# A change to a kernel

A Trainium2 kernel in Tile. Each change is traced through the code before it is run; then its result is given, and at the end why.

## The inputs

From the reference program:

~~~python
kernel_name = 'mk_adaln_ffn_d1_seqx_r2_eb3615'
_drawn_inputs = setup_inputs
def setup_inputs(seed: int=0):
    np.random.seed(seed)
    _w = jnp.asarray
    def _rec_inputs():
        import jax
        import jax.numpy as jnp
        _rk = jax.random.key(seed)
        x = -0.0003929 + 0.9999 * jax.random.normal(jax.random.fold_in(_rk, 1), (4, 1024, 512), jnp.float32)
        _lenS = 1024 - jax.random.randint(jax.random.fold_in(_rk, 7), (4,), 0, max(1, 1024 // 4) + 1, jnp.int32)
        _lenS2 = 1024 - jax.random.randint(jax.random.fold_in(_rk, 8), (4,), 0, max(1, 1024 // 4) + 1, jnp.int32)
        itok_B_0_63 = jax.random.randint(jax.random.fold_in(_rk, 11), (4,), 0, 64, jnp.int32)
        return (x, itok_B_0_63)
    x, itok_B_0_63 = _rec_inputs()
    def _L0_cond_setup():
        import jax, jax.numpy as jnp
        import numpy as np
        NUM_CATEGORIES = 64
        INPUT_DIM = 512
        HIDDEN_DIM = 512
        B = 128
        S = 64
        key = jax.random.key(seed)
        kx, kc, kw = jax.random.split(key, 3)
        x = jax.random.normal(kx, (B, S, INPUT_DIM), dtype=jnp.float32)
        cat_ids = jax.random.randint(kc, (B,), 0, NUM_CATEGORIES, dtype=jnp.int32)
        W = 0.02 * jax.random.normal(kw, (NUM_CATEGORIES, INPUT_DIM, HIDDEN_DIM), dtype=jnp.float32)
        b = jnp.zeros((NUM_CATEGORIES, HIDDEN_DIM), dtype=jnp.float32)
        return {'x': x, 'cat_ids': cat_ids, 'W': W, 'b': b}
    _L0_cond_all = _L0_cond_setup()
    _L0_cond_in = {k: v for k, v in _L0_cond_all.items() if k in ('W', 'b')}
    del _L0_cond_all
    def _L0_ffn_setup():
        import math
        import jax, jax.numpy as jnp
        import numpy as np
        B, S, D, F, E = (8, 1024, 512, 2048, 8)
        CAPACITY_FACTOR = 1.0
        key = jax.random.key(seed)
        k1, k2, k3, k4 = jax.random.split(key, 4)
        x = jax.random.normal(k1, (B, S, D), dtype=jnp.float32)
        Wr = jax.random.normal(k2, (D, E), dtype=jnp.float32) * (1.0 / math.sqrt(D))
        W1 = jax.random.normal(k3, (E, D, F), dtype=jnp.float32) * (1.0 / math.sqrt(D))
        W2 = jax.random.normal(k4, (E, F, D), dtype=jnp.float32) * (1.0 / math.sqrt(F))
        return {'x': x, 'Wr': Wr, 'W1': W1, 'W2': W2}
    _L0_ffn_all = _L0_ffn_setup()
    _L0_ffn_in = {k: v for k, v in _L0_ffn_all.items() if k in ('Wr', 'W1', 'W2')}
    del _L0_ffn_all
    return {'x': x, 'itok_B_0_63': itok_B_0_63, 'L0_cond_W': _L0_cond_in['W'], 'L0_cond_b': _L0_cond_in['b'], 'L0_ffn_Wr': _L0_ffn_in['Wr'], 'L0_ffn_W1': _L0_ffn_in['W1'], 'L0_ffn_W2': _L0_ffn_in['W2']}
def setup_inputs(seed=0):
    import zlib
    import numpy as np
    out = dict(_drawn_inputs(seed))
    spreads = {'L0_cond_b': (0.0, 0.1)}
    factors = {}
    for name, (base, spread) in spreads.items():
        noise = np.random.default_rng([zlib.crc32(name.encode()), seed]).standard_normal(out[name].shape)
        drawn = base * np.exp(spread * noise) if base else spread * noise
        out[name] = jnp.asarray(drawn.astype(out[name].dtype))
    for name, factor in factors.items():
        out[name] = (out[name] * factor).astype(out[name].dtype)
    return out
~~~

## The kernel

This version passes the check below.

~~~python
from contextlib import ExitStack
import concourse.bass as bass
import concourse.tile as tile
from concourse import mybir
from concourse.masks import make_identity, make_upper_triangular
from concourse._compat import with_exitstack
F32 = mybir.dt.float32
I32 = mybir.dt.int32
AF = mybir.ActivationFunctionType
ALU = mybir.AluOpType
AX = mybir.AxisListType
PSUM = bass.MemoryType.PSUM
DRAM = bass.MemoryType.DRAM
P = 128
FAR = 8192.0
@with_exitstack
def kernel_body(
    ctx: ExitStack,
    tc: tile.TileContext,
    x: bass.AP,
    cat: bass.AP,
    cond_w: bass.AP,
    cond_b: bass.AP,
    wr: bass.AP,
    w1: bass.AP,
    w2: bass.AP,
    out: bass.AP,
):
    nc = tc.nc
    B, S, D = x.shape
    NCAT = cond_w.shape[0]
    E, _, F = w1.shape
    T = B * S
    CAP = -(-T // E)
    KC = D // P
    NT = T // P
    GT = S // P
    XT = 4
    CT = XT * P
    HT = CT // 2
    SC = CAP // P
    HK = KC // 2
    HC = SC // 2
    HD = D // 2
    HB = 2
    NG = F // (2 * HB * P)
    W1G = 3
    NS = E * SC
    Q = 32
    ROW = 2
    xf = x.rearrange("b s d -> (b s) d")
    of = out.rearrange("b s d -> (b s) d")
    const = ctx.enter_context(tc.tile_pool(name="const", bufs=1))
    dram = ctx.enter_context(tc.tile_pool(name="dram", bufs=1, space=DRAM))
    w1p = ctx.enter_context(tc.tile_pool(name="w1p", bufs=W1G))
    xg = ctx.enter_context(tc.tile_pool(name="xg", bufs=SC))
    def keep_warm(pool, n):
        ps = pool.tile([P, D], F32, tag="t", name="ps_idle")
        for _ in range(n):
            nc.tensor.matmul(ps, lhsT=idle[:, 0:P], rhs=idle, start=True, stop=True)
    latest = [None]
    def behind(f, *at):
        with tc.issue_after(latest[0].ins):
            f(*at)
    def unordered(group, ins):
        tc.declare_no_dep(ins.ins, group=group, reason="distinct rows")
        tc.add_to_no_dep_group(group, ins.ins)
    cat_sb = const.tile([1, B], I32, name="cat_sb")
    nc.sync.dma_start(out=cat_sb, in_=cat.unsqueeze(0))
    ident = const.tile([P, P], F32, name="ident")
    make_identity(nc, ident)
    idle = const.tile([P, D], F32, name="idle")
    nc.vector.memset(idle, 0.0)
    wr_sb = const.tile([P, KC, Q], F32, name="wr_sb")
    nc.vector.memset(wr_sb, 0.0)
    nc.scalar.dma_start(
        out=wr_sb[:, :, 0:E], in_=wr.rearrange("(kc p) e -> p kc e", p=P)
    )
    zeros = const.tile([P, T * ROW // P], F32, name="zeros")
    nc.vector.memset(zeros, 0.0)
    slots = dram.tile([T, ROW], F32, name="slots")
    nc.scalar.dma_start(out=slots.rearrange("(p s) r -> p (s r)", p=P), in_=zeros)
    before = const.tile([P, P], F32, name="before")
    make_upper_triangular(nc, before, diag=False)
    ones = const.tile([P, P], F32, name="ones")
    nc.gpsimd.memset(ones, 1.0)
    def counted(name, shape, pattern, base=0, per_partition=0):
        whole = const.tile(shape, I32, name=f"{name}_i")
        nc.gpsimd.iota(whole, pattern=pattern, base=base, channel_multiplier=per_partition)
        real = const.tile(shape, F32, name=name)
        nc.vector.tensor_copy(real, whole)
        return real
    near = counted("near", [P, NT], [[P, NT]], base=-int(FAR), per_partition=1)
    first = counted("first", [P, E], [[-1, E]], base=E)
    carry = const.tile([P, E], F32, name="carry")
    nc.vector.memset(carry, 0.0)
    wrc = [const.tile([P, KC, Q], F32, name=f"wrc_{b}") for b in range(B)]
    for t in wrc:
        nc.vector.memset(t, 0.0)
    xc_dram = dram.tile([T, D], F32, name="xc_dram")
    table = const.tile([P, E, SC, ROW], F32, name="table")
    src_row = const.tile([P, NS], I32, name="src_row")
    dst_row = const.tile([P, NS], I32, name="dst_row")
    BANK = {1: "x", 2: "z", 3: "y", 4: "x", 5: "y", 6: "x", 7: "x"}
    OPENS = (1, 2, 5)
    LAST = {"x": 4, "y": 3, "z": 2}
    banks = {}
    def bank(pool, key, k, shape, name, bufs):
        tag = BANK[k]
        if k in OPENS:
            at = "_".join(str(n) for n in key)
            banks[key, tag] = pool.tile(shape, F32, tag=tag, bufs=bufs, name=f"{name}{tag}_{at}")
        return banks[key, tag]
    def sums(eng, a11, a12, a21, a22, s1, s2, s4):
        eng.tensor_tensor(s1, a21, a22, ALU.add)
        eng.tensor_tensor(a21, a11, a21, ALU.subtract)
        eng.tensor_tensor(s2, s1, a11, ALU.subtract)
        eng.tensor_tensor(s4, a12, s2, ALU.subtract)
    def differences(eng, b11, b12, b21, b22, t1, t2, t4):
        eng.tensor_tensor(t1, b12, b11, ALU.subtract)
        eng.tensor_tensor(b12, b22, b12, ALU.subtract)
        eng.tensor_tensor(t2, b22, t1, ALU.subtract)
        eng.tensor_tensor(t4, b21, t2, ALU.subtract)
    w1s, w2s = {}, {}
    def load_w1(e, g):
        t = w1p.tile([P, 7, HK, HB * P], F32, tag="w1", name=f"w1_{e}_{g}")
        for half in range(2):
            f = half * F // 2 + g * HB * P
            nc.sync.dma_start(
                out=t[:, 2 * half : 2 * half + 2, :, :].rearrange("p a k f -> p (a k) f"),
                in_=w1[e, :, f : f + HB * P].rearrange("(k p) f -> p k f", p=P),
            )
        w1s[e, g] = t
    def sum_w1(e, g):
        sums(nc.vector, *(w1s[e, g][:, k, :, :] for k in range(7)))
    with (
        tc.tile_pool(name="xin", bufs=3) as xin,
        tc.tile_pool(name="cw", bufs=2) as cwp,
        tc.tile_pool(name="wt", bufs=1) as wtp,
        tc.tile_pool(name="xt", bufs=4) as xtp,
        tc.tile_pool(name="xs", bufs=2) as xsp,
        tc.tile_pool(name="rt", bufs=2) as rt,
        tc.tile_pool(name="parts", bufs=1) as parts,
        tc.tile_pool(name="xco", bufs=1) as xco,
        tc.tile_pool(name="ps_l", bufs=1, space=PSUM) as ps_l,
        tc.tile_pool(name="ps_t", bufs=2, space=PSUM) as ps_t,
        tc.tile_pool(name="ps_x", bufs=1, space=PSUM) as ps_x,
    ):
        cond, xrows, xT, xS, wT, logits, routed = {}, {}, {}, {}, {}, {}, {}
        def load_batch(b):
            n = nc.sync.value_load(cat_sb[0:1, b : b + 1], min_val=0, max_val=NCAT - 1)
            w = cwp.tile([P, KC, D], F32, tag="cw", bufs=3, name=f"cw_{b}")
            nc.sync.dma_start(
                out=w,
                in_=cond_w[bass.ds(n, 1), :, :].rearrange("o (kc p) h -> p (o kc) h", p=P),
            )
            bias = cwp.tile([P, D], F32, tag="cb", bufs=3, name=f"cb_{b}")
            nc.sync.dma_start(
                out=bias, in_=cond_b[bass.ds(n, 1), :].to_broadcast([P, D])
            )
            bias_t = cwp.tile([P, KC], F32, tag="cbt", bufs=3, name=f"cbt_{b}")
            nc.sync.dma_start(
                out=bias_t, in_=cond_b[bass.ds(n, 1), :].rearrange("o (kc p) -> p (o kc)", p=P)
            )
            b11, b12, b21, b22 = (
                w[:, i * HK : (i + 1) * HK, j * HD : (j + 1) * HD]
                for i in range(2)
                for j in range(2)
            )
            wd = cwp.tile([P, 4, HK, HD], F32, tag="wd", name=f"wd_{b}")
            t1, t2, t3, t4 = (wd[:, k, :, :] for k in range(4))
            later_sums[b] = (b11, b12, b21, b22, t1, t2, t3, t4)
            cond[b] = (w, bias, bias_t, {1: b11, 2: b21, 3: b22, 4: t4, 5: t1, 6: t2, 7: t3})
        later_sums = {}
        def sum_w(b):
            b11, b12, b21, b22, t1, t2, t3, t4 = later_sums.pop(b)
            nc.vector.tensor_tensor(t1, b12, b11, ALU.subtract)
            nc.vector.tensor_tensor(t2, b22, t1, ALU.subtract)
            nc.vector.tensor_tensor(t3, b22, b12, ALU.subtract)
            nc.vector.tensor_tensor(t4, b21, t2, ALU.subtract)
        def load_x(c):
            t = xin.tile([P, XT, D], F32, tag="x", name=f"x_{c}")
            nc.sync.dma_start(
                out=t,
                in_=xf[c * CT : (c + 1) * CT, :].rearrange("(j p) d -> p j d", p=P),
            )
            xrows[c] = t
        def transpose_x(b, i):
            c, j = b * 2 + i // XT, i % XT
            if j == 0:
                xT[c] = xtp.tile([P, KC, CT], F32, tag="xT", name=f"xT_{c}")
            ps = ps_t.tile([P, KC, P], F32, tag="t", name=f"ps_xT_{c}_{j}")
            for kc in range(KC):
                nc.tensor.transpose(ps[:, kc, :], xrows[c][:, j, kc * P : (kc + 1) * P], ident)
            nc.scalar.copy(xT[c][:, :, j * P : (j + 1) * P], ps)
            if j == XT - 1:
                a11, a12, a21, a22 = (
                    xT[c][:, k * HK : (k + 1) * HK, half * HT : (half + 1) * HT]
                    for half in range(2)
                    for k in range(2)
                )
                t = xsp.tile([P, 4, HK, HT], F32, tag="xs", name=f"xs_{c}")
                s1, s2, s3, s4 = (t[:, k, :, :] for k in range(4))
                nc.vector.tensor_tensor(s1, a21, a22, ALU.add)
                nc.vector.tensor_tensor(s2, s1, a11, ALU.subtract)
                nc.vector.tensor_tensor(s3, a11, a21, ALU.subtract)
                nc.vector.tensor_tensor(s4, a12, s2, ALU.subtract)
                xS[c] = {1: a11, 2: a12, 3: s4, 4: a22, 5: s1, 6: s2, 7: s3}
        def transpose_w(b, hc):
            if hc == 0:
                wT[b] = wtp.tile([P, KC, D], F32, tag="wT", name=f"wT_{b}")
            ps = ps_t.tile([P, KC, P], F32, tag="t", name=f"ps_wT_{b}_{hc}")
            for kc in range(KC):
                nc.tensor.transpose(
                    ps[:, kc, :], cond[b][0][:, kc, hc * P : (hc + 1) * P], ident
                )
            nc.scalar.copy(wT[b][:, hc, :].rearrange("p (k n) -> p k n", n=P), ps)
        sums_of = {}
        def through(b):
            ps = ps_l.tile([P, D], F32, tag="m", name=f"ps_wr_{b}")
            for hc in range(KC):
                nc.tensor.matmul(
                    ps[hc * Q : (hc + 1) * Q, :],
                    lhsT=wr_sb[:, hc, :],
                    rhs=wT[b][:, hc, :],
                    start=True,
                    stop=True,
                )
            part = parts.tile([P, D], F32, tag="part", bufs=2, name=f"part_w_{b}")
            nc.scalar.copy(part, ps)
            ps = ps_l.tile([P, 1], F32, tag="n", name=f"ps_off_{b}")
            for hc in range(KC):
                nc.tensor.matmul(
                    ps[hc * Q : (hc + 1) * Q, :],
                    lhsT=wr_sb[:, hc, :],
                    rhs=cond[b][2][:, hc : hc + 1],
                    start=True,
                    stop=True,
                )
            off = rt.tile([P, 1], F32, tag="off", name=f"off_{b}")
            nc.vector.tensor_copy(off, ps)
            sums_of[b] = (part, off)
        def summed(into, part, name):
            n = D // P
            ps = ps_l.tile([P, n, P], F32, tag="n", name=name)
            for j in range(n):
                nc.tensor.transpose(ps[:, j, :], part[:, j * P : (j + 1) * P], ident)
            nc.vector.tensor_reduce(
                into, ps.rearrange("p j (g q) -> p j q g", q=Q)[:, :, 0:E, :], AX.X, ALU.add
            )
        def through_summed(b):
            summed(wrc[b][:, :, 0:E], sums_of[b][0], f"ps_wrT_{b}")
        def router(b, half):
            c = b * 2 + half
            ps = ps_l.tile([P, CT], F32, tag="m", name=f"ps_lT_{c}")
            for kc in range(KC):
                nc.tensor.matmul(
                    ps[kc * Q : (kc + 1) * Q, :],
                    lhsT=wrc[b][:, kc, :],
                    rhs=xT[c][:, kc, :],
                    start=True,
                    stop=True,
                )
            part = parts.tile([P, CT], F32, tag="part", bufs=2, name=f"part_{c}")
            nc.scalar.activation(part, ps, AF.Identity, bias=sums_of[b][1])
            logits[c] = part
        def router_summed(b, half):
            if half == 0:
                logits[b, "all"] = rt.tile([P, GT, E], F32, tag="lg", name=f"lg_{b}")
            lg = logits[b, "all"]
            c = b * 2 + half
            summed(lg[:, half * XT : (half + 1) * XT, :], logits.pop(c), f"ps_l_{c}")
        def over_experts(ap):
            return ap.unsqueeze(2).to_broadcast([P, GT, E])
        def choose(b):
            lg = logits.pop((b, "all"))
            top = rt.tile([P, GT], F32, tag="top", name=f"top_{b}")
            nc.vector.tensor_reduce(top, lg, AX.X, ALU.max)
            won = rt.tile([P, GT, E], F32, tag="won", name=f"won_{b}")
            nc.vector.tensor_tensor(won, lg, over_experts(top), ALU.is_equal)
            nc.vector.tensor_tensor(
                won, won, first.unsqueeze(1).to_broadcast([P, GT, E]), ALU.mult
            )
            best = rt.tile([P, GT], F32, tag="best", name=f"best_{b}")
            nc.vector.tensor_reduce(best, won, AX.X, ALU.max)
            hot = rt.tile([P, GT, E], F32, tag="hot", name=f"hot_{b}")
            nc.vector.tensor_tensor(hot, won, over_experts(best), ALU.is_equal)
            past = rt.tile([P, GT, E], F32, tag="past", name=f"past_{b}")
            nc.vector.tensor_copy(past[:, 0, :], carry)
            for j in range(1, GT):
                nc.vector.tensor_tensor(
                    past[:, j, :], past[:, j - 1, :], hot[:, j - 1, :], ALU.add
                )
            nc.vector.tensor_tensor(carry, past[:, GT - 1, :], hot[:, GT - 1, :], ALU.add)
            ex = rt.tile([P, GT, E], F32, tag="ex", name=f"ex_{b}")
            nc.vector.tensor_tensor(ex, lg, over_experts(top), ALU.subtract)
            nc.scalar.activation(ex, ex, AF.Exp)
            total = rt.tile([P, GT], F32, tag="total", name=f"total_{b}")
            nc.vector.tensor_reduce(total, ex, AX.X, ALU.add)
            row = rt.tile([P, GT, ROW], F32, tag="row", bufs=B, name=f"row_{b}")
            nc.vector.reciprocal(row[:, :, 0], total)
            nc.vector.tensor_copy(row[:, :, 1], near[:, b * GT : (b + 1) * GT])
            routed[b] = (hot, past, best, row)
        def rank(b):
            hot, past, best, row = routed.pop(b)
            rk = ps_l.tile([P, GT, E], F32, tag="n", name=f"rk_{b}")
            nc.tensor.matmul(rk, lhsT=before, rhs=hot, start=True, stop=False)
            nc.tensor.matmul(rk, lhsT=ones, rhs=past, start=False, stop=True)
            own = rt.tile([P, GT, E], F32, tag="own", name=f"own_{b}")
            nc.vector.tensor_tensor(own, rk, hot, ALU.mult)
            r = rt.tile([P, GT], F32, tag="r", name=f"r_{b}")
            nc.vector.tensor_reduce(r, own, AX.X, ALU.add)
            over = rt.tile([P, GT], F32, tag="over", name=f"over_{b}")
            nc.vector.tensor_scalar(over, r, float(CAP), FAR, ALU.is_ge, ALU.mult)
            at = rt.tile([P, GT], F32, tag="at", name=f"at_{b}")
            nc.vector.scalar_tensor_tensor(at, best, -float(CAP), r, ALU.mult, ALU.add)
            dest = rt.tile([P, GT], I32, tag="dest", bufs=B, name=f"dest_{b}")
            nc.vector.scalar_tensor_tensor(dest, at, float(E * CAP), over, ALU.add, ALU.add)
            for j in range(GT):
                unordered(
                    "slots",
                    nc.gpsimd.indirect_dma_start(
                        out=slots,
                        out_offset=bass.IndirectOffsetOnAxis(ap=dest[:, j : j + 1], axis=0),
                        in_=row[:, j, :],
                        in_offset=None,
                        bounds_check=T - 1,
                        oob_is_err=False,
                    ),
                )
        def linear(b, g, k):
            key = ("lin", b, g)
            c = b * 2 + g
            ps = bank(ps_x, key, k, [P, 2, HD], "xc", bufs=2 if BANK[k] == "x" else 1)
            _, bias, _, right = cond[b]
            for j in range(2):
                for kc in range(HK):
                    nc.tensor.matmul(
                        ps[:, j, :],
                        lhsT=xS[c][k][:, kc, j * P : (j + 1) * P],
                        rhs=right[k][:, kc, :],
                        start=(k in OPENS and j == 0 and kc == 0),
                        stop=(k == LAST[BANK[k]] and j == 1 and kc == HK - 1),
                        skip_group_check=True,
                    )
            def plus_bias(into, half):
                nc.vector.tensor_tensor(
                    into,
                    ps,
                    bias[:, half * HD : (half + 1) * HD].unsqueeze(1).to_broadcast([P, 2, HD]),
                    ALU.add,
                )
            def block(i, j):
                return xco.tile([P, 2, HD], F32, tag=f"c{i}{j}", name=f"xc{i}{j}_{c}")
            def done(t, i, j):
                at = c * CT + i * HT
                nc.sync.dma_start(
                    out=xc_dram[at : at + HT, j * HD : (j + 1) * HD].rearrange(
                        "(j p) d -> p j d", p=P
                    ),
                    in_=t,
                )
            if k in (1, 6, 7):
                banks[key, k] = parts.tile([P, 2, HD], F32, tag=f"s{k}", name=f"s{k}_{b}_{g}")
                plus_bias(banks[key, k], 0 if k == 1 else 1)
            if k in (2, 3):
                t = block(0, int(k == 3))
                latest[0] = nc.vector.tensor_tensor(
                    t, ps, banks.pop((key, 1 if k == 2 else 6)), ALU.add
                )
                done(t, 0, int(k == 3))
            if k == 7:
                t = block(1, 1)
                nc.vector.tensor_tensor(t, banks[key, "y"], banks.pop((key, 7)), ALU.add)
                done(t, 1, 1)
            if k == 4:
                t = block(1, 0)
                plus_bias(t, 0)
                done(t, 1, 0)
        ORDER = (
            [(0, k) for k in (1, 2, 6, 5, 7)]
            + [(1, 1), (0, 4), (0, 3)]
            + [(1, k) for k in (6, 5, 7, 2, 4, 3)]
        )
        X, WT, WM, WS = transpose_x, transpose_w, through, through_summed
        R, RS = router, router_summed
        beside = {
            (0, 0): [(sum_w, 0), (WM, 0)],
            (0, 1): [(X, 0, 4), (X, 0, 5), (WS, 0)],
            (0, 2): [(X, 0, 6), (X, 0, 7), (R, 0, 0)],
            (0, 3): [(WT, 1, 0)],
            (0, 4): [(WT, 1, 1), (RS, 0, 0)],
            (0, 5): [(WT, 1, 2), (R, 0, 1)],
            (0, 6): [(WT, 1, 3)],
            (0, 7): [(X, 1, 0), (WM, 1), (RS, 0, 1), (choose, 0)],
            (0, 8): [(X, 1, 1), (behind, sum_w, 1)],
            (0, 9): [(X, 1, 2), (WS, 1)],
            (0, 10): [(X, 1, 3)],
            (0, 11): [(X, 1, 4), (R, 1, 0)],
            (0, 12): [(X, 1, 5), (rank, 0)],
            (0, 13): [(X, 1, 6), (X, 1, 7), (RS, 1, 0)],
            (1, 0): [(R, 1, 1), (WT, 2, 0)],
            (1, 1): [(WT, 2, 1)],
            (1, 2): [(RS, 1, 1), (choose, 1), (WT, 2, 2)],
            (1, 3): [(WT, 2, 3)],
            (1, 4): [(X, 2, 0), (WM, 2)],
            (1, 5): [(X, 2, 1), (rank, 1)],
            (1, 6): [(X, 2, 2), (WS, 2)],
            (1, 7): [(X, 2, 3)],
            (1, 8): [(X, 2, 4), (R, 2, 0)],
            (1, 9): [(X, 2, 5), (behind, sum_w, 2)],
            (1, 10): [(X, 2, 6), (RS, 2, 0)],
            (1, 11): [(X, 2, 7)],
            (1, 12): [(R, 2, 1), (WT, 3, 0)],
            (1, 13): [(WT, 3, 1)],
            (2, 0): [(WT, 3, 2), (RS, 2, 1), (choose, 2)],
            (2, 1): [(X, 3, 0), (WT, 3, 3)],
            (2, 2): [(X, 3, 1), (WM, 3)],
            (2, 3): [(X, 3, 2), (rank, 2)],
            (2, 4): [(X, 3, 3), (WS, 3)],
            (2, 5): [(X, 3, 4)],
            (2, 6): [(X, 3, 5), (R, 3, 0)],
            (2, 7): [(X, 3, 6)],
            (2, 8): [(X, 3, 7), (RS, 3, 0)],
            (2, 9): [(behind, sum_w, 3)],
            (2, 10): [(R, 3, 1)],
            (2, 12): [(RS, 3, 1), (choose, 3)],
            (2, 11): [(behind, sum_w1, 0, 0)],
            (3, 2): [(rank, 3)],
            (3, 4): [(behind, sum_w1, 0, 1)],
            (3, 7): [(behind, sum_w1, 0, 2)],
        }
        loads = {
            (0, 0): [(load_x, 3)],
            (0, 2): [(load_x, 4)],
            (0, 11): [(load_x, 5)],
            (1, 0): [(load_batch, 3), (load_x, 6)],
            (1, 5): [(load_w1, 0, 0)],
            (1, 8): [(load_x, 7)],
            (1, 12): [(load_w1, 0, 1)],
            (2, 3): [(load_w1, 0, 2)],
        }
        with tc.manual_schedule(engines={mybir.EngineType.PE, mybir.EngineType.SP}):
            load_x(0)
            load_batch(0)
            load_x(1)
            load_batch(1)
            load_x(2)
            load_batch(2)
            keep_warm(ps_t, 6)
            for i in range(XT):
                transpose_x(0, i)
            for hc in range(KC):
                transpose_w(0, hc)
            for b in range(B):
                for i, (g, k) in enumerate(ORDER):
                    linear(b, g, k)
                    for f, *at in loads.get((b, i), []) + beside.get((b, i), []):
                        f(*at)
            keep_warm(ps_t, 7)
        nc.scalar.dma_start(
            out=table.rearrange("p e c r -> p e (c r)"),
            in_=slots.rearrange("(e p c) r -> p e (c r)", e=E, c=SC),
        )
        token = table.rearrange("p e c r -> p (e c) r")[:, :, 1]
        nc.gpsimd.tensor_scalar(src_row, token, FAR, float(T - 1), ALU.add, ALU.min)
        nc.gpsimd.tensor_scalar(dst_row, token, FAR, None, ALU.add)
    xep = ctx.enter_context(tc.tile_pool(name="xep", bufs=1, reuse_waits="tile"))
    snap = ctx.enter_context(tc.tile_pool(name="snap", bufs=1, reuse_waits="tile"))
    xr = ctx.enter_context(tc.tile_pool(name="xr", bufs=SC, reuse_waits="tile"))
    rowp = ctx.enter_context(tc.tile_pool(name="rowp", bufs=2, reuse_waits="tile"))
    hp = ctx.enter_context(tc.tile_pool(name="hp", bufs=NG, reuse_waits="tile"))
    w2p = ctx.enter_context(tc.tile_pool(name="w2p", bufs=1, reuse_waits="tile"))
    ps_e = ctx.enter_context(tc.tile_pool(name="ps_e", bufs=2, space=PSUM, reuse_waits="tile"))
    ps_p = ctx.enter_context(tc.tile_pool(name="ps_p", bufs=2, space=PSUM, reuse_waits="tile"))
    rows, residual, xes, hs = {}, {}, {}, {}
    def load_w2(e):
        names = ("b11", "b12", "b21", "b22", "t1", "t2", "t4")
        t = {k: w2p.tile([P, NG * HB, D // 2], F32, tag=k, name=f"w2_{k}_{e}") for k in names}
        for k in ("b11", "b21", "b12", "b22"):
            i, j = int(k[1]) - 1, int(k[2]) - 1
            nc.sync.dma_start(
                out=t[k],
                in_=w2[
                    e, i * F // 2 : (i + 1) * F // 2, j * D // 2 : (j + 1) * D // 2
                ].rearrange("(m p) d -> p m d", p=P),
            )
        w2s[e] = t
    def sum_w2(e, part):
        m = slice(part * NG * HB // 2, (part + 1) * NG * HB // 2)
        names = ("b11", "b12", "b21", "b22", "t1", "t2", "t4")
        differences(nc.vector, *(w2s[e][k][:, m, :] for k in names))
    def gather(e, pool, source, into, at):
        for c in range(SC):
            n = e * SC + c
            into[n] = pool.tile([P, D], F32, tag="rows", name=f"rows_{n}")
            nc.gpsimd.indirect_dma_start(
                out=into[n],
                out_offset=None,
                in_=source,
                in_offset=bass.IndirectOffsetOnAxis(ap=at[:, c : c + 1], axis=0),
            )
    def fetch(e):
        at = rowp.tile([P, 2 * SC], I32, tag="at", name=f"at_{e}")
        n = min(2 * SC, NS - e * SC)
        nc.vector.tensor_copy(at[:, 0:n], src_row[:, e * SC : e * SC + n])
        gather(e, xr, xf, residual, at[:, 0:SC])
        if e + 1 < E:
            gather(e + 1, xg, xc_dram, rows, at[:, SC : 2 * SC])
    def transpose_rows(e, c):
        if c == 0:
            xes[e] = xep.tile([P, 7, HK, HC * P], F32, tag="xe", name=f"xe_{e}")
        t = xes[e]
        r = rows.pop(e * SC + c)
        ps = ps_e.tile([P, KC, P], F32, tag="t", name=f"ps_e_{e}_{c}")
        for kc in range(KC):
            nc.tensor.transpose(ps[:, kc, :], r[:, kc * P : (kc + 1) * P], ident)
        half, at = divmod(c, HC)
        nc.vector.tensor_copy(
            t[:, 2 * half : 2 * half + 2, :, at * P : (at + 1) * P].rearrange(
                "p b k n -> p (b k) n"
            ),
            ps,
        )
        if c == SC - 1:
            differences(nc.vector, *(t[:, k, :, :] for k in (0, 2, 1, 3, 4, 5, 6)))
    LEFT = {1: 0, 2: 1, 3: 6, 4: 3, 5: 4, 6: 5, 7: 2}
    RIGHT1 = {1: 0, 2: 1, 3: 3, 4: 6, 5: 4, 6: 5, 7: 2}
    RIGHT2 = {1: "b11", 2: "b21", 3: "b22", 4: "t4", 5: "t1", 6: "t2", 7: "b12"}
    def first_layer(e, g, k):
        key = (1, e, g)
        ps = bank(ps_p, key, k, [P, HB, HC * P], "h", bufs=2)
        for j in range(HB):
            for kc in range(HK):
                nc.tensor.matmul(
                    ps[:, j, :],
                    lhsT=w1s[e, g][:, LEFT[k], kc, j * P : (j + 1) * P],
                    rhs=xes[e][:, RIGHT1[k], kc, :],
                    start=(k in OPENS and j == 0 and kc == 0),
                    stop=(k == LAST[BANK[k]] and j == HB - 1 and kc == HK - 1),
                    skip_group_check=True,
                )
        if k == 1:
            hs[e, g] = hp.tile([P, 7, HB, HC * P], F32, tag="h", name=f"h_{e}_{g}")
        h = hs[e, g]
        if k in (1, 6, 7):
            banks[key, k] = snap.tile([P, HB, HC * P], F32, tag=f"s{k}", name=f"s{k}_{e}_{g}")
            nc.scalar.copy(banks[key, k], ps)
        def total(into, ps, part):
            latest[0] = nc.vector.tensor_tensor(into, ps, part, ALU.add)
            nc.scalar.activation(into, into, AF.Relu)
        if k == 2:
            total(h[:, 0, :, :], ps, banks.pop((key, 1)))
        if k == 7:
            total(h[:, 3, :, :], banks[key, "y"], banks.pop((key, 7)))
        if k == 4:
            nc.scalar.activation(h[:, 1, :, :], ps, AF.Relu)
        if k == 3:
            total(h[:, 2, :, :], ps, banks.pop((key, 6)))
            sums(nc.vector, *(h[:, i, :, :] for i in range(7)))
    def second_layer(e, k):
        key = (2, e)
        ps = bank(ps_p, key, k, [P, HC, HD], "y", bufs=2)
        def add(ps, half, at, part):
            n = e * SC + half * HC + at
            row = residual[n][:, part * HD : (part + 1) * HD]
            nc.vector.scalar_tensor_tensor(
                row, ps[:, at, :], table[:, e, half * HC + at, 0:1], row, ALU.mult, ALU.add
            )
        for at in range(HC):
            for m in range(NG * HB):
                nc.tensor.matmul(
                    ps[:, at, :],
                    lhsT=hs[e, m // HB][:, LEFT[k], m % HB, at * P : (at + 1) * P],
                    rhs=w2s[e][RIGHT2[k]][:, m, :],
                    start=(k in OPENS and at == 0 and m == 0),
                    stop=(k == LAST[BANK[k]] and at == HC - 1 and m == NG * HB - 1),
                    skip_group_check=True,
                )
            if k in (1, 2):
                add(ps, 0, at, 0)
            if k in (6, 3):
                add(ps, 0, at, 1)
            if k == 7:
                add(ps, 1, at, 1)
                add(banks[key, "y"], 1, at, 1)
            if k == 4:
                add(ps, 1, at, 0)
            if k in (3, 4):
                n = e * SC + (k == 4) * HC + at
                unordered(
                    "out",
                    nc.gpsimd.indirect_dma_start(
                        out=of,
                        out_offset=bass.IndirectOffsetOnAxis(ap=dst_row[:, n : n + 1], axis=0),
                        in_=residual.pop(n),
                        in_offset=None,
                        bounds_check=T - 1,
                        oob_is_err=False,
                    )
                )
    with tc.manual_schedule(engines={mybir.EngineType.SP}):
        gather(0, xg, xc_dram, rows, src_row)
        for c in range(SC):
            transpose_rows(0, c)
        for e in range(E):
            for g in range(NG):
                first_layer(e, g, 1)
                first_layer(e, g, 2)
                if g > 0:
                    first_layer(e, g - 1, 4)
                    first_layer(e, g - 1, 3)
                    ahead = e * NG + g - 1 + W1G
                    if ahead < E * NG:
                        load_w1(*divmod(ahead, NG))
                    if ahead > W1G and ahead <= E * NG:
                        behind(sum_w1, *divmod(ahead - 1, NG))
                if g >= 2:
                    behind(sum_w2, e, g - 2)
                if g == 1:
                    behind(fetch, e)
                if e == 0 and g > 0:
                    if g == 1:
                        load_w2(0)
                    q = slice((g - 1) * T // (NG - 1) // P * P, g * T // (NG - 1) // P * P)
                    nc.sync.dma_start(out=of[q, :], in_=xf[q, :])
                first_layer(e, g, 6)
                first_layer(e, g, 5)
                first_layer(e, g, 7)
            second_layer(e, 1)
            first_layer(e, NG - 1, 4)
            first_layer(e, NG - 1, 3)
            if (e + 1) * NG - 1 + W1G < E * NG:
                load_w1(e + 1, W1G - 1)
            if e + 1 < E:
                behind(sum_w1, e + 1, W1G - 2)
            for c, k in enumerate((2, 6, 5, 7)):
                second_layer(e, k)
                if e + 1 < E:
                    transpose_rows(e + 1, c)
            second_layer(e, 3)
            second_layer(e, 4)
            if e + 1 < E:
                load_w2(e + 1)
_INS = ["x", "itok_B_0_63", "L0_cond_W", "L0_cond_b", "L0_ffn_Wr", "L0_ffn_W1", "L0_ffn_W2"]
_OUTS = [((4, 1024, 512), "float32")]
def kernel(**inputs):
    import numpy as _np
    import concourse.bacc as _bacc
    import concourse.tile as _tile
    from concourse import mybir as _mybir
    from concourse.bass_utils import run_bass_kernel_spmd as _run
    nc = _bacc.Bacc("TRN2", target_bir_lowering=False, num_devices=1)
    arrays, args = {}, []
    for name in _INS:
        a = _np.ascontiguousarray(inputs[name])
        arrays[f"in_{name}_dram"] = a
        args.append(
            nc.dram_tensor(
                f"in_{name}_dram", a.shape, _mybir.dt.from_np(a.dtype), kind="ExternalInput"
            ).ap()
        )
    for i, (shape, dtype) in enumerate(_OUTS):
        dt = _mybir.dt.from_np(_np.dtype(dtype))
        args.append(nc.dram_tensor(f"out_{i}_dram", shape, dt, kind="ExternalOutput").ap())
    with _tile.TileContext(nc) as tc:
        kernel_body(tc, *args)
    r = _run(nc, [arrays], core_ids=[0])
    return r.results[0]["out_0_dram"]
~~~

## The check

Each version is built for the chip and then run in the instruction-level simulator with its race detector on. The run must end, and the outputs must be finite and agree with the reference within bounds. A version can fail by a data race, a semaphore race, a deadlock, NaN or inf, wrong values, a read of memory that it has not written, or a refusal by the build. The simulator fills memory that was never written with NaN and refuses most reads of bytes that still belong to an earlier tile. Tile gives a tile its slot at its first write; tiles of one tag take their slots in the order in which the code first writes them, while other ready work may be reordered; a deadlock over slots is found when the kernel is built.

## Change 1, to the kernel above

~~~diff
--- before.py
+++ after.py
@@ -97,8 +97,8 @@
     wrc = [const.tile([P, KC, Q], F32, name=f"wrc_{b}") for b in range(B)]
     for t in wrc:
         nc.vector.memset(t, 0.0)
-    xc_dram = dram.tile([T, D], F32, name="xc_dram")
-    table = const.tile([P, E, SC, ROW], F32, name="table")
+    xc_dram = [dram.tile([T, HD], F32, name=f"xc{j}_dram") for j in range(2)]
+    table = const.tile([P, SC, E, ROW], F32, name="table")
     src_row = const.tile([P, NS], I32, name="src_row")
     dst_row = const.tile([P, NS], I32, name="dst_row")
     BANK = {1: "x", 2: "z", 3: "y", 4: "x", 5: "y", 6: "x", 7: "x"}
@@ -141,7 +141,6 @@
         tc.tile_pool(name="xs", bufs=2) as xsp,
         tc.tile_pool(name="rt", bufs=2) as rt,
         tc.tile_pool(name="parts", bufs=1) as parts,
-        tc.tile_pool(name="xco", bufs=1) as xco,
         tc.tile_pool(name="ps_l", bufs=1, space=PSUM) as ps_l,
         tc.tile_pool(name="ps_t", bufs=2, space=PSUM) as ps_t,
         tc.tile_pool(name="ps_x", bufs=1, space=PSUM) as ps_x,
@@ -313,9 +312,9 @@
             over = rt.tile([P, GT], F32, tag="over", name=f"over_{b}")
             nc.vector.tensor_scalar(over, r, float(CAP), FAR, ALU.is_ge, ALU.mult)
             at = rt.tile([P, GT], F32, tag="at", name=f"at_{b}")
-            nc.vector.scalar_tensor_tensor(at, best, -float(CAP), r, ALU.mult, ALU.add)
+            nc.vector.scalar_tensor_tensor(at, r, float(E), best, ALU.mult, ALU.subtract)
             dest = rt.tile([P, GT], I32, tag="dest", bufs=B, name=f"dest_{b}")
-            nc.vector.scalar_tensor_tensor(dest, at, float(E * CAP), over, ALU.add, ALU.add)
+            nc.vector.scalar_tensor_tensor(dest, at, float(E), over, ALU.add, ALU.add)
             for j in range(GT):
                 unordered(
                     "slots",
@@ -331,7 +330,11 @@
         def linear(b, g, k):
             key = ("lin", b, g)
             c = b * 2 + g
-            ps = bank(ps_x, key, k, [P, 2, HD], "xc", bufs=2 if BANK[k] == "x" else 1)
+            if (b, g, k) == (B - 1, 1, 5):
+                banks[key, "y"] = ps_l.tile([P, 2, HD], F32, tag="m", name="xcy_last")
+                ps = banks[key, "y"]
+            else:
+                ps = bank(ps_x, key, k, [P, 2, HD], "xc", bufs=2 if BANK[k] == "x" else 1)
             _, bias, _, right = cond[b]
             for j in range(2):
                 for kc in range(HK):
@@ -350,31 +353,27 @@
                     bias[:, half * HD : (half + 1) * HD].unsqueeze(1).to_broadcast([P, 2, HD]),
                     ALU.add,
                 )
-            def block(i, j):
-                return xco.tile([P, 2, HD], F32, tag=f"c{i}{j}", name=f"xc{i}{j}_{c}")
             def done(t, i, j):
                 at = c * CT + i * HT
                 nc.sync.dma_start(
-                    out=xc_dram[at : at + HT, j * HD : (j + 1) * HD].rearrange(
-                        "(j p) d -> p j d", p=P
-                    ),
+                    out=xc_dram[j][at : at + HT, :].rearrange("(j p) d -> p j d", p=P),
                     in_=t,
                 )
             if k in (1, 6, 7):
-                banks[key, k] = parts.tile([P, 2, HD], F32, tag=f"s{k}", name=f"s{k}_{b}_{g}")
+                banks[key, k] = parts.tile(
+                    [P, 2, HD], F32, tag=f"s{k}", bufs=2, name=f"s{k}_{b}_{g}"
+                )
                 plus_bias(banks[key, k], 0 if k == 1 else 1)
             if k in (2, 3):
-                t = block(0, int(k == 3))
-                latest[0] = nc.vector.tensor_tensor(
-                    t, ps, banks.pop((key, 1 if k == 2 else 6)), ALU.add
-                )
+                t = banks.pop((key, 1 if k == 2 else 6))
+                latest[0] = nc.vector.tensor_tensor(t, ps, t, ALU.add)
                 done(t, 0, int(k == 3))
-            if k == 7:
-                t = block(1, 1)
-                nc.vector.tensor_tensor(t, banks[key, "y"], banks.pop((key, 7)), ALU.add)
+            if k == (7 if b < B - 1 else 5):
+                t = banks.pop((key, 7))
+                nc.vector.tensor_tensor(t, banks[key, "y"], t, ALU.add)
                 done(t, 1, 1)
             if k == 4:
-                t = block(1, 0)
+                t = parts.tile([P, 2, HD], F32, tag="c", bufs=2, name=f"xc10_{c}")
                 plus_bias(t, 0)
                 done(t, 1, 0)
         ORDER = (
@@ -382,6 +381,10 @@
             + [(1, 1), (0, 4), (0, 3)]
             + [(1, k) for k in (6, 5, 7, 2, 4, 3)]
         )
+        ORDERS = [ORDER] * (B - 1) + [
+            [(g, k) for g in range(2) for k in (1, 2, 6, 7, 4)]
+            + [(g, k) for k in (5, 3) for g in range(2)]
+        ]
         X, WT, WM, WS = transpose_x, transpose_w, through, through_summed
         R, RS = router, router_summed
         beside = {
@@ -420,15 +423,14 @@
             (2, 4): [(X, 3, 3), (WS, 3)],
             (2, 5): [(X, 3, 4)],
             (2, 6): [(X, 3, 5), (R, 3, 0)],
-            (2, 7): [(X, 3, 6)],
-            (2, 8): [(X, 3, 7), (RS, 3, 0)],
+            (2, 7): [(X, 3, 6), (X, 3, 7)],
+            (2, 8): [(R, 3, 1), (RS, 3, 0)],
             (2, 9): [(behind, sum_w, 3)],
-            (2, 10): [(R, 3, 1)],
-            (2, 12): [(RS, 3, 1), (choose, 3)],
+            (2, 10): [(RS, 3, 1), (choose, 3)],
             (2, 11): [(behind, sum_w1, 0, 0)],
-            (3, 2): [(rank, 3)],
-            (3, 4): [(behind, sum_w1, 0, 1)],
-            (3, 7): [(behind, sum_w1, 0, 2)],
+            (3, 0): [(rank, 3)],
+            (3, 5): [(behind, sum_w1, 0, 1)],
+            (3, 9): [(behind, sum_w1, 0, 2)],
         }
         loads = {
             (0, 0): [(load_x, 3)],
@@ -453,18 +455,20 @@
             for hc in range(KC):
                 transpose_w(0, hc)
             for b in range(B):
-                for i, (g, k) in enumerate(ORDER):
+                for i, (g, k) in enumerate(ORDERS[b]):
                     linear(b, g, k)
                     for f, *at in loads.get((b, i), []) + beside.get((b, i), []):
                         f(*at)
-            keep_warm(ps_t, 7)
+            keep_warm(ps_t, 2)
         nc.scalar.dma_start(
-            out=table.rearrange("p e c r -> p e (c r)"),
-            in_=slots.rearrange("(e p c) r -> p e (c r)", e=E, c=SC),
+            out=table.rearrange("p c e r -> p (c e r)"),
+            in_=slots.rearrange("(p s) r -> p (s r)", p=P),
         )
-        token = table.rearrange("p e c r -> p (e c) r")[:, :, 1]
-        nc.gpsimd.tensor_scalar(src_row, token, FAR, float(T - 1), ALU.add, ALU.min)
-        nc.gpsimd.tensor_scalar(dst_row, token, FAR, None, ALU.add)
+        token = table[:, :, :, 1].rearrange("p c e -> p e c")
+        for row, *ops in ((src_row, float(T - 1), ALU.add, ALU.min), (dst_row, None, ALU.add)):
+            nc.gpsimd.tensor_scalar(
+                row.rearrange("p (e c) -> p e c", c=SC), token, FAR, *ops
+            )
     xep = ctx.enter_context(tc.tile_pool(name="xep", bufs=1, reuse_waits="tile"))
     snap = ctx.enter_context(tc.tile_pool(name="snap", bufs=1, reuse_waits="tile"))
     xr = ctx.enter_context(tc.tile_pool(name="xr", bufs=SC, reuse_waits="tile"))
@@ -490,40 +494,52 @@
         m = slice(part * NG * HB // 2, (part + 1) * NG * HB // 2)
         names = ("b11", "b12", "b21", "b22", "t1", "t2", "t4")
         differences(nc.vector, *(w2s[e][k][:, m, :] for k in names))
-    def gather(e, pool, source, into, at):
-        for c in range(SC):
-            n = e * SC + c
-            into[n] = pool.tile([P, D], F32, tag="rows", name=f"rows_{n}")
-            nc.gpsimd.indirect_dma_start(
-                out=into[n],
-                out_offset=None,
-                in_=source,
-                in_offset=bass.IndirectOffsetOnAxis(ap=at[:, c : c + 1], axis=0),
-            )
+    def gather(e, pool, sources, into, at):
+        n = D // len(sources)
+        for j, source in enumerate(sources):
+            for c in range(SC):
+                if j == 0:
+                    into[e * SC + c] = pool.tile(
+                        [P, D], F32, tag="rows", name=f"rows_{e * SC + c}"
+                    )
+                nc.gpsimd.indirect_dma_start(
+                    out=into[e * SC + c][:, j * n : (j + 1) * n],
+                    out_offset=None,
+                    in_=source,
+                    in_offset=bass.IndirectOffsetOnAxis(ap=at[:, c : c + 1], axis=0),
+                )
     def fetch(e):
         at = rowp.tile([P, 2 * SC], I32, tag="at", name=f"at_{e}")
         n = min(2 * SC, NS - e * SC)
         nc.vector.tensor_copy(at[:, 0:n], src_row[:, e * SC : e * SC + n])
-        gather(e, xr, xf, residual, at[:, 0:SC])
+        gather(e, xr, [xf], residual, at[:, 0:SC])
         if e + 1 < E:
             gather(e + 1, xg, xc_dram, rows, at[:, SC : 2 * SC])
-    def transpose_rows(e, c):
-        if c == 0:
+    def transpose_rows(e, c, parts=range(2)):
+        if e not in xes:
             xes[e] = xep.tile([P, 7, HK, HC * P], F32, tag="xe", name=f"xe_{e}")
         t = xes[e]
-        r = rows.pop(e * SC + c)
-        ps = ps_e.tile([P, KC, P], F32, tag="t", name=f"ps_e_{e}_{c}")
-        for kc in range(KC):
-            nc.tensor.transpose(ps[:, kc, :], r[:, kc * P : (kc + 1) * P], ident)
+        r = rows[e * SC + c]
         half, at = divmod(c, HC)
+        n = len(parts)
+        lo = parts[0] * HK
+        ps = ps_e.tile([P, KC, P], F32, tag="t", name=f"ps_e_{e}_{c}_{lo}")
+        for kc in range(n * HK):
+            nc.tensor.transpose(ps[:, kc, :], r[:, (lo + kc) * P : (lo + kc + 1) * P], ident)
         nc.vector.tensor_copy(
-            t[:, 2 * half : 2 * half + 2, :, at * P : (at + 1) * P].rearrange(
-                "p b k n -> p (b k) n"
-            ),
-            ps,
+            t[
+                :, 2 * half + parts[0] : 2 * half + parts[0] + n, :, at * P : (at + 1) * P
+            ].rearrange("p b k n -> p (b k) n"),
+            ps[:, 0 : n * HK, :],
         )
         if c == SC - 1:
-            differences(nc.vector, *(t[:, k, :, :] for k in (0, 2, 1, 3, 4, 5, 6)))
+            b11, b21, b12, b22, t1, t2, t4 = (t[:, k, :, :] for k in range(7))
+            if 0 in parts:
+                nc.vector.tensor_tensor(t1, b12, b11, ALU.subtract)
+            if 1 in parts:
+                nc.vector.tensor_tensor(t2, b22, t1, ALU.subtract)
+                nc.vector.tensor_tensor(b12, b22, b12, ALU.subtract)
+                nc.vector.tensor_tensor(t4, b21, t2, ALU.subtract)
     LEFT = {1: 0, 2: 1, 3: 6, 4: 3, 5: 4, 6: 5, 7: 2}
     RIGHT1 = {1: 0, 2: 1, 3: 3, 4: 6, 5: 4, 6: 5, 7: 2}
     RIGHT2 = {1: "b11", 2: "b21", 3: "b22", 4: "t4", 5: "t1", 6: "t2", 7: "b12"}
@@ -544,7 +560,9 @@
             hs[e, g] = hp.tile([P, 7, HB, HC * P], F32, tag="h", name=f"h_{e}_{g}")
         h = hs[e, g]
         if k in (1, 6, 7):
-            banks[key, k] = snap.tile([P, HB, HC * P], F32, tag=f"s{k}", name=f"s{k}_{e}_{g}")
+            banks[key, k] = snap.tile(
+                [P, HB, HC * P], F32, tag=f"s{k}", bufs=1 + (k == 1), name=f"s{k}_{e}_{g}"
+            )
             nc.scalar.copy(banks[key, k], ps)
         def total(into, ps, part):
             latest[0] = nc.vector.tensor_tensor(into, ps, part, ALU.add)
@@ -565,7 +583,7 @@
             n = e * SC + half * HC + at
             row = residual[n][:, part * HD : (part + 1) * HD]
             nc.vector.scalar_tensor_tensor(
-                row, ps[:, at, :], table[:, e, half * HC + at, 0:1], row, ALU.mult, ALU.add
+                row, ps[:, at, :], table[:, half * HC + at, e, 0:1], row, ALU.mult, ALU.add
             )
         for at in range(HC):
             for m in range(NG * HB):
@@ -599,31 +617,42 @@
                         oob_is_err=False,
                     )
                 )
-    with tc.manual_schedule(engines={mybir.EngineType.SP}):
+    def between(e, g):
+        if g > 0:
+            first_layer(e, g - 1, 4)
+            first_layer(e, g - 1, 3)
+            ahead = e * NG + g - 1 + W1G
+            if ahead < E * NG:
+                load_w1(*divmod(ahead, NG))
+            if ahead > W1G and ahead <= E * NG:
+                behind(sum_w1, *divmod(ahead - 1, NG))
+        if g >= 2:
+            behind(sum_w2, e, g - 2)
+        if g == 1:
+            behind(fetch, e)
+        if e == 0 and g > 0:
+            if g == 1:
+                load_w2(0)
+            q = slice((g - 1) * T // (NG - 1) // P * P, g * T // (NG - 1) // P * P)
+            nc.sync.dma_start(out=of[q, :], in_=xf[q, :])
+    with tc.manual_schedule(engines={mybir.EngineType.PE, mybir.EngineType.SP}):
         gather(0, xg, xc_dram, rows, src_row)
-        for c in range(SC):
-            transpose_rows(0, c)
+        for k, part in ((1, [0]), (5, [0]), (2, [1])):
+            for c in range(SC):
+                transpose_rows(0, c, part)
+                if (k, c) in ((1, HC - 1), (5, SC - 1), (2, HC - 1)):
+                    for g in range(2):
+                        first_layer(0, g, k)
         for e in range(E):
             for g in range(NG):
+                if e == 0 and g < 2:
+                    between(e, g)
+                    first_layer(e, g, 6)
+                    first_layer(e, g, 7)
+                    continue
                 first_layer(e, g, 1)
                 first_layer(e, g, 2)
-                if g > 0:
-                    first_layer(e, g - 1, 4)
-                    first_layer(e, g - 1, 3)
-                    ahead = e * NG + g - 1 + W1G
-                    if ahead < E * NG:
-                        load_w1(*divmod(ahead, NG))
-                    if ahead > W1G and ahead <= E * NG:
-                        behind(sum_w1, *divmod(ahead - 1, NG))
-                if g >= 2:
-                    behind(sum_w2, e, g - 2)
-                if g == 1:
-                    behind(fetch, e)
-                if e == 0 and g > 0:
-                    if g == 1:
-                        load_w2(0)
-                    q = slice((g - 1) * T // (NG - 1) // P * P, g * T // (NG - 1) // P * P)
-                    nc.sync.dma_start(out=of[q, :], in_=xf[q, :])
+                between(e, g)
                 first_layer(e, g, 6)
                 first_layer(e, g, 5)
                 first_layer(e, g, 7)
~~~

### Trace

**Step 1, the hunks.**
- `xc_dram` becomes two DRAM tiles [T, HD]. `table` becomes [P, SC, E, ROW].
- Pool `xco` goes. Tags `s1`, `s6`, `s7` of `parts` get bufs=2, and a new tag `c` has bufs=2.
- `dest` becomes r·E − best + E + over.
- `linear(3,1,5)` opens its "y" in `ps_l` tag `m`. Block results are made in place in the snapshot tiles. C22 of the last batch is formed at k=5.
- `ORDERS` gives batch 3 its own order. `beside` moves some entries. `keep_warm` drops from 7 to 2.
- The table load and `src_row`/`dst_row` use new views.
- `gather` takes a list of sources. `transpose_rows` can do one column half.
- `snap` tag `s1` has bufs=2. `between` holds the moved code. Expert 0 gets a new opening, and PE becomes manual in phase two.

**Step 2, slot numbering.** `first` is iota base 8, step −1, so best = 8 − e. Then r·8 − best + 8 = 8r + e. For r = 0, e = 7 this gives 7; for r = 511, e = 7 it gives 4095 = T−1. At r = 512 the value is at least 4096 plus 8192, so `bounds_check=T - 1` drops it. All values are exact in fp32. The load `"(p s) r -> p (s r)"` puts index 32p + s into partition p, and s = 8c + e in `p c e r`. Hence r = 4p + c, the same rank placement as the old `(e p c)`. `token` is permuted to `p e c`, and the output view has column e·4 + c, which matches `n = e * SC + c`. `second_layer` reads `table[:, half * HC + at, e, 0:1]`, consistent. The unpacked calls are (FAR, 4095, add, min) and (FAR, None, add), as before. An unfilled slot has token 0, so its dst is 8192 and is skipped, and its src clips to 4095. Closed.

**Step 3, arithmetic of the last batch.** Order: g0 1,2,6,7,4; g1 the same; then 5g0, 5g1, 3g0, 3g1, which is 14 entries. Bank x collects 1, 6, 7, 4 in the same sequence as before, since 5 goes to y. Snapshot s7 holds p1+p6+p7+bias. At k=5, y = p5 and `tensor_tensor(t, banks[key, "y"], t, ALU.add)` gives C22. At k=3, y = p5+p3 plus s6 gives C12. That equals the old sums. For b < 3 the test is k == 7, and y was opened by the 5 just before. Does `banks.pop((key, 7))` find its entry? k=7 at index 3 (g0) and 8 (g1) precedes k=5 at 10 and 11. Yes.

**Step 4, banks.** Two y accumulators are open together, and `ps_x` y has one buffer. The second is `ps_l` tag `m`, [128,2,256] fp32 = 2 KiB, one bank, whose previous user is `ps_lT_7` at (2,8). Its k=3 call looks up `banks[key,"y"]`, which the special branch stored. Each bank is cleared by one `start` at j=0, kc=0, so no group clears another's bits. PSUM count: 2 (`m`,`n`) + 2 + 4 = 8, unchanged.

**Step 5, slots in `parts`.** s6_3_0 and s6_3_1 both live until k=3, and s7 likewise until k=5; two buffers cover them. s1 ends at k=2. The in-place add reads and writes the same elements, with one PSUM input. The outgoing DMA reads the tile before its release. SP's code order at batch 3 is C11, C21, C11, C21, C22, C22, C12, C12, each after its producer. No cycle.

**Step 6, SBUF, phase one.** Growth is 2048, so a byte sum is needed.
- const 7296, w1p 43008, xg 8192: 58496.
- xin 24576, cw/cb/cbt/wd 47200, wt 8192, xt 32768, xs 16384: 187616.
- rt: six 256-byte tags ×2 = 3072, seven 32-byte tags ×2 = 448, row 256, dest 128: 191520.
- parts: 4096 + 12288 + 4096 = 20480: 212000.

The Trainium skill's SBUF page gives 224 − 16 KiB, about 208 KiB. It fits by about 800 bytes; a hidden allocation inside the mask helpers is not printed. Phase two: 58496 + 14336 + 8192 + 8192 + 64 + 57344 + 57344 = 203968, fits.

**Step 7, `beside`.** X(3,7) at (2,7) precedes R(3,1) at (2,8). RS(3,0) follows R(3,0) from (2,6), and RS(3,1), choose(3) at (2,10) precede rank(3) at (3,0). part_7 takes the slot of part_w_3, last read at (2,4). xs_7 takes xs_5's slot, read until index 13 of batch 2; its first reader is index 5 of batch 3, so DVE may write it late. PE at rank(3) waits for DVE, which depends only on earlier PE work. sum_w1(0,2) at (3,9) has its weights from (2,3).

**Step 8, split gather.** Each `xc_dram[j]` is a whole DRAM tensor with row 256, and the destination is `[:, j*256:(j+1)*256]`. The j=0 round allocates all four rows; j=1 fills the other halves. `done` writes `xc_dram[j]` for every (c, i, j): k=2→(0,0), 3→(0,1), 4→(1,0), 7 or 5→(1,1). Complete.

**Step 9, expert 0's opening.** Does the loop run part [0] twice? Yes: both the k=1 and k=5 passes do c=0..3 with [0]. The second pass rewrites planes 0 and 2 with identical values and recomputes t1 = plane2 − plane0; b12 is only altered later, in part [1] at c=3. So the repetition is waste, not error. `rows[...]` is no longer popped, so the lookup succeeds. The repeated tile name resembles `ps_idle`, which the passing code also makes twice in one pool.

k=1 after c=1 reads plane 0, both column blocks written. k=5 after c=3 reads plane 4, t1. k=2 after c=1 of part [1] reads plane 1. Then t2, b12, t4 follow before 6 and 7 read planes 5 and 2. Only `ps[:, 0:2, :]` is read, which was written.

**Step 10, slots in phase two.** After the opening, x, y, z each hold g=0 and g=1, two buffers each; s1 has two. g=0: 6, 7. g=1: `between` runs 4 and 3 of g0, freeing x, y, s6, then 6, 7. g=2: x takes g0's slot, already finished; `between` closes g1; y opens at 5. s6 has one buffer, and k=3 of g−1 always precedes. h tiles are first written at k=2 in order g0, g1. PE in code order meets second_layer(e,1) with x of g=3 still open, two buffers. transpose_rows(e+1) follows first_layer(e,3,3), so xep's single slot is free. rows for e+1 wait on transposes of e, which come earlier. No cycle found.

**Step 11, weighing.** No fault closed as real. The riskiest new access is the second y accumulator in `ps_l`; it is closed by `banks[key, "y"] = ps_l.tile(...)` together with the `start` of k=5. The remaining doubts are the margin of about 800 bytes and manual PE order. The forecast is a pass.

Verdict before the run: it passes the check (chance of passing: 84 in 100).

### Result

The version passed the check. It also gave the right result on a Trainium2 chip.

## Why change 1 passed

A near version deadlocked:

~~~text
DeadlockException: Deadlock detected!
Tile w1_0_3_1628 (needed by I-1629, InstDMACopy from kernel.py::129) is waiting for a slot of tag 'w1' of pool 'w1p' (bufs=3); all of that tag's slots are held by w1_0_0_770, w1_0_1_935, w1_0_2_1061.
Tile s6_0_1_1603 (needed by I-1604, InstTensorCopy from kernel.py::564) is waiting for a slot of tag 's6' of pool 'snap' (bufs=1); all of that tag's slots are held by s6_0_0_1589.
If the tiles on a line above must be live at the same time, raise bufs= for their tag or give some of them another tag.
  line 693, in kernel: with _tile.TileContext(nc) as tc:
~~~

From that version to this one:

~~~diff
--- before.py
+++ after.py
@@ -561,5 +561,7 @@
         h = hs[e, g]
         if k in (1, 6, 7):
-            banks[key, k] = snap.tile([P, HB, HC * P], F32, tag=f"s{k}", name=f"s{k}_{e}_{g}")
+            banks[key, k] = snap.tile(
+                [P, HB, HC * P], F32, tag=f"s{k}", bufs=1 + (k == 1), name=f"s{k}_{e}_{g}"
+            )
             nc.scalar.copy(banks[key, k], ps)
         def total(into, ps, part):
@@ -645,7 +647,7 @@
             for g in range(NG):
                 if e == 0 and g < 2:
+                    between(e, g)
                     first_layer(e, g, 6)
                     first_layer(e, g, 7)
-                    between(e, g)
                     continue
                 first_layer(e, g, 1)
~~~

The place that broke in the near version is `snap` tag `s6`, which has one buffer: `bufs=1 + (k == 1)` gives two only to `s1`. `s6_0_0` is filled at k=6 of group 0 and last read by `total(h[:, 2, :, :], ps, banks.pop((key, 6)))` at k=3 of that group, and k=3 runs inside `between(0, 1)`.

In the near version `between(e, g)` came after `first_layer(e, g, 6)` and `first_layer(e, g, 7)`. The copy into `s6_0_1` needed the slot of `s6_0_0`. PE is in manual order, and k=7 of group 1 accumulates into the x bank which that copy must read first. So k=7 could not pass, and k=3 of group 0 behind it could not free the slot. The message names exactly this pair. `w1_0_3` waited as a consequence, because `w1_0_0` is still read by k=4 and k=3 of group 0.

Here `between(e, g)` stands before k=6, so each k=3 precedes the next group's k=6. The original loop had the same order.

The deciding rule, from the message and the code: in a fixed engine order, a slot's last reader, or the matmul it waits for, must come before work on that same engine that needs the slot's next tile. The message does not name `s1`; its second buffer alone is not run.

The trace in hindsight. Step 10 decided it: "s6 has one buffer, and k=3 of g−1 always precedes" is the order whose loss deadlocked the near version. Step 11 ranked the second y accumulator in `ps_l` as riskiest instead; the near run points to the slot order.

Step 7 is false in "its first reader is index 5 of batch 3": k=1 and k=2 of group 1 read views of `xT_7`, so PE first reads `xs_7` at index 7, by k=6. The close is unaffected.

The byte sums recount to 212000 and 203968. Step 6's unseen-helper doubt, step 9's inference about repeated names and the manual PE order are settled for this build by the pass.

To carry over. When PE is put in manual order and a group's closing call moves past the next group's calls, check for each single-buffer tag that the last reader of the old tile is issued before the first PE instruction that must wait for the new tile's writer.
